# A change to a kernel

A Trainium2 kernel in Tile for eight cores. Each change is traced through the code before it is run; then its result is given, and at the end why.

## The inputs

From the reference program:

~~~python
kernel_name = 'mk_sandwich_d1_jaxref_r4_9d045a'
~~~

The reference program's inputs, by name, type and shape, before any split over the cores:

~~~text
L0_attn_x: bfloat16 [8, 1024, 256]
L0_attn_W_in: bfloat16 [1024, 256]
L0_attn_conv_w: bfloat16 [512, 1, 4]
L0_attn_conv_b: bfloat16 [512]
L0_attn_Wx: bfloat16 [96, 512]
L0_attn_Wdt: bfloat16 [512, 64]
L0_attn_b_dt: bfloat16 [512]
L0_attn_A_log: bfloat16 [512, 16]
L0_attn_Dp: bfloat16 [512]
L0_attn_conv_w_b: bfloat16 [512, 1, 4]
L0_attn_conv_b_b: bfloat16 [512]
L0_attn_Wx_b: bfloat16 [96, 512]
L0_attn_Wdt_b: bfloat16 [512, 64]
L0_attn_b_dt_b: bfloat16 [512]
L0_attn_A_log_b: bfloat16 [512, 16]
L0_attn_Dp_b: bfloat16 [512]
L0_attn_W_out: bfloat16 [256, 512]
L0_ffn_router_w: bfloat16 [256, 8]
L0_ffn_router_b: bfloat16 [8]
L0_ffn_sw1: bfloat16 [256, 512]
L0_ffn_sb1: bfloat16 [512]
L0_ffn_sw2: bfloat16 [512, 256]
L0_ffn_sb2: bfloat16 [256]
L0_ffn_rw1: bfloat16 [8, 256, 512]
L0_ffn_rb1: bfloat16 [8, 512]
L0_ffn_rw2: bfloat16 [8, 512, 256]
L0_ffn_rb2: bfloat16 [8, 256]
~~~

## The kernel

This version passes the check below.

~~~python
import concourse.tile as tile
import concourse.bass as bass
from concourse.bass import AP
from concourse import mybir
F32 = mybir.dt.float32
BF = mybir.dt.bfloat16
I32 = mybir.dt.int32
ACT = mybir.ActivationFunctionType
OP = mybir.AluOpType
ENG = mybir.EngineType
T, D, ED, EB, N, E, H = 1024, 256, 512, 4, 16, 8, 512
HF = 512
SEGS = [(0, 0, 512), (1, 512, 512), (0, 512, 256), (1, 256, 256), (0, 768, 256), (1, 0, 256)]
EPS = 1e-5
def input_shard_spec():
    return {"L0_attn_x": (("core_a", "core_b", "hbm"), None, None)}
def kernel(tc: tile.TileContext, ins: dict, outs: list) -> None:
    nc = tc.nc
    V, S, G, PE, SP = nc.vector, nc.scalar, nc.gpsimd, nc.tensor, nc.sync
    i = {k[3:]: v for k, v in ins.items()}
    out = outs[0]
    import contextlib
    ctx = contextlib.ExitStack()
    with ctx:
        cst = ctx.enter_context(tc.sbuf_pool(name="cst", bufs=1))
        wk = ctx.enter_context(tc.sbuf_pool(name="wk", bufs=2))
        dr = ctx.enter_context(tc.tile_pool(name="dr", bufs=1, space=bass.MemoryType.DRAM))
        ps = ctx.enter_context(tc.psum_pool(name="ps", bufs=1))
        ovp = ctx.enter_context(tc.sbuf_pool(name="ov", bufs=1))
        ov_at = [0]
        class Ov:
            def tile(self, shape, dt, name):
                n = 2 if dt == BF else 4
                for v in shape[1:]:
                    n *= v
                o = ov_at[0]
                ov_at[0] = o + (n + 31) // 32 * 32
                return ovp.tile(list(shape), dt, name=name, offset=o)
        ov = Ov()
        def mt(name="m", dt=F32, shape=(128, 512)):
            return ps.tile(list(shape), dt, name=name, tag="m", bufs=3)
        ident = cst.tile([128, 128], BF, name="ident")
        G.memset(ident[:], 1.0)
        G.affine_select(out=ident[:], in_=ident[:], compare_op=OP.is_equal, fill=0.0, base=0,
                        pattern=[[-1, 128]], channel_multiplier=1)
        xs = cst.tile([128, 8, 256], BF, name="xs")
        xr = i["attn_x"][0].rearrange("(a p) d -> p a d", p=128)
        SP.dma_start(out=xs[:, 0:4, :], in_=xr[:, 0:4, :])
        wi_raw = ov.tile([128, 8, 256], BF, name="wi_raw")
        wir = i["attn_W_in"].rearrange("(a p) d -> p a d", p=128)
        S.dma_start(out=wi_raw[:, 0:4, :], in_=wir[:, 0:4, :])
        SP.dma_start(out=xs[:, 4:8, :], in_=xr[:, 4:8, :])
        cw, cb, wx_raw, wdt_raw, bdt, alog, dp = [], [], [], [], [], [], []
        for d in range(2):
            sfx = "_b" if d else ""
            q = SP if d == 0 else S
            t = cst.tile([128, 4, 4], BF, name=f"cw{d}")
            q.dma_start(out=t[:], in_=i["attn_conv_w" + sfx].rearrange("(a p) o k -> p a (o k)", p=128))
            cw.append(t)
            t = cst.tile([128, 4], BF, name=f"cb{d}")
            q.dma_start(out=t[:], in_=i["attn_conv_b" + sfx].rearrange("(a p) -> p a", p=128))
            cb.append(t)
            t = ov.tile([96, 512], BF, name=f"wxr{d}")
            q.dma_start(out=t[:], in_=i["attn_Wx" + sfx][:, :])
            wx_raw.append(t)
            t = ov.tile([128, 4, 64], BF, name=f"wdtr{d}")
            q.dma_start(out=t[:], in_=i["attn_Wdt" + sfx].rearrange("(a p) r -> p a r", p=128))
            wdt_raw.append(t)
            t = cst.tile([128, 4], BF, name=f"bdt{d}")
            q.dma_start(out=t[:], in_=i["attn_b_dt" + sfx].rearrange("(a p) -> p a", p=128))
            bdt.append(t)
            t = cst.tile([128, 4, 16], BF, name=f"alog{d}")
            q.dma_start(out=t[:], in_=i["attn_A_log" + sfx].rearrange("(a p) n -> p a n", p=128))
            alog.append(t)
            t = cst.tile([128, 4], BF, name=f"dp{d}")
            q.dma_start(out=t[:], in_=i["attn_Dp" + sfx].rearrange("(a p) -> p a", p=128))
            dp.append(t)
        S.dma_start(out=wi_raw[:, 4:8, :], in_=wir[:, 4:8, :])
        wo_raw = ov.tile([128, 2, 512], BF, name="wo_raw")
        S.dma_start(out=wo_raw[:], in_=i["attn_W_out"].rearrange("(a p) e -> p a e", p=128))
        zz = cst.tile([128, 128], BF, name="zz")
        V.memset(zz[:], 0.0)
        zd = [dr.tile([128, 16, 128], BF, name=f"zd{k}") for k in range(4)]
        for k in range(4):
            SP.dma_start(out=zd[k][:], in_=zz[:].unsqueeze(1).to_broadcast([128, 16, 128]))
        cdr = [dr.tile([16, T], BF, name=f"cdr{d}") for d in range(2)]
        fw = {}
        rwt = cst.tile([128, 2, 8], BF, name="rwt")
        brow1 = cst.tile([128, 512], BF, name="brow1")
        brow2 = cst.tile([128, 256], BF, name="brow2")
        browr = cst.tile([128, 8], BF, name="browr")
        def load_ffn():
            w1 = fw["w1"] = ovp.tile([128, 9, 2, 512], BF, name="w1", offset=0)
            w2 = fw["w2"] = ovp.tile([128, 9, 4, 256], BF, name="w2", offset=9 * 2048)
            for t in (brow1, brow2, browr):
                V.memset(t[:], 0.0)
            for e in range(8):
                SP.dma_start(out=w1[:, e], in_=i["ffn_rw1"][e].rearrange("(k p) h -> p k h", p=128))
                SP.dma_start(out=w2[:, e], in_=i["ffn_rw2"][e].rearrange("(k p) h -> p k h", p=128))
            SP.dma_start(out=w1[:, 8], in_=i["ffn_sw1"].rearrange("(k p) h -> p k h", p=128))
            SP.dma_start(out=w2[:, 8], in_=i["ffn_sw2"].rearrange("(k p) h -> p k h", p=128))
            SP.dma_start(out=rwt[:], in_=i["ffn_router_w"].rearrange("(k p) h -> p k h", p=128))
            SP.dma_start(out=brow1[0:8, :], in_=i["ffn_rb1"][:, :])
            SP.dma_start(out=brow1[8:9, :], in_=i["ffn_sb1"][:].unsqueeze(0))
            SP.dma_start(out=brow2[0:8, :], in_=i["ffn_rb2"][:, :])
            SP.dma_start(out=brow2[8:9, :], in_=i["ffn_sb2"][:].unsqueeze(0))
            SP.dma_start(out=browr[0:1, :], in_=i["ffn_router_b"][:].unsqueeze(0))
        def rsqrt(var_ap, k, nm):
            ve = wk.tile([128, k], F32, name=f"ve_{nm}")
            y = wk.tile([128, k], F32, name=f"ry_{nm}")
            t = wk.tile([128, k], F32, name=f"rt_{nm}")
            V.tensor_scalar(ve[:], var_ap, EPS, None, OP.add)
            V.tensor_scalar(y[:].bitcast(I32), ve[:].bitcast(I32), -0.5, 1597463007.0, OP.mult, OP.add)
            for _ in range(3):
                V.scalar_tensor_tensor(t[:], y[:], -0.5, ve[:], OP.mult, OP.mult)
                V.tensor_tensor(t[:], t[:], y[:], OP.mult)
                V.scalar_tensor_tensor(y[:], t[:], 1.5, y[:], OP.add, OP.mult)
            return y
        def meanvar(aps, nm):
            k = len(aps)
            mv = wk.tile([128, k, 2], F32, name=f"mv_{nm}")
            for j, ap in enumerate(aps):
                st = wk.tile([128, 6], F32, name=f"st_{nm}")
                V.bn_stats(st[:], ap)
                V.bn_aggr(mv[:, j, :], st[:])
            return mv
        wiT = ov.tile([128, 2, 1024], BF, name="wiT")
        wxT = [ov.tile([128, 4, 96], BF, name=f"wxT{d}") for d in range(2)]
        wdtT = [ov.tile([64, 512], BF, name=f"wdtT{d}") for d in range(2)]
        woT = cst.tile([128, 4, 256], BF, name="woT")
        def tr_win(half):
            p = mt("ptr", BF, (128, 2, 4, 128))
            for m in range(4):
                for k in range(2):
                    PE.transpose(p[:, k, m, :], wi_raw[:, half * 4 + m, k * 128:(k + 1) * 128], ident[:])
            V.tensor_copy(wiT[:, :, half * 512:(half + 1) * 512], p[:].rearrange("p k m c -> p k (m c)"))
        def tr_wx(d):
            p = mt("ptr", BF, (128, 4, 96))
            for k in range(4):
                PE.transpose(p[:, k, :], wx_raw[d][:, k * 128:(k + 1) * 128], ident[0:96, 0:96])
            V.tensor_copy(wxT[d][:, :, 0:64], p[:, :, 0:64])
            V.tensor_copy(wxT[d][:, :, 64:80], p[:, :, 80:96])
            V.tensor_copy(wxT[d][:, :, 80:96], p[:, :, 64:80])
            p2 = mt("ptr", BF, (64, 4, 128))
            for k in range(4):
                PE.transpose(p2[:, k, :], wdt_raw[d][:, k, :], ident[:])
            V.tensor_copy(wdtT[d][:], p2[:].rearrange("p k c -> p (k c)"))
        def tr_wo():
            p = mt("ptr", BF, (128, 4, 2, 128))
            for a in range(2):
                for k in range(4):
                    PE.transpose(p[:, k, a, :], wo_raw[:, a, k * 128:(k + 1) * 128], ident[:])
            S.mul(woT[:], p[:].rearrange("p k a c -> p k (a c)"), 0.5)
        xnT = ov.tile([128, 2, T], BF, name="xnT")
        xfp = ov.tile([128, 4, T + 6], BF, name="xfp")
        sz = cst.tile([128, 4, T], BF, name="sz")
        V.memset(xfp[:, :, 0:3], 0.0)
        V.memset(xfp[:, :, T + 3:T + 6], 0.0)
        def ln1(half):
            mv = meanvar([xs[:, half * 4 + j, :] for j in range(4)], "h")
            rs = rsqrt(mv[:, :, 1], 4, "h")
            nm = wk.tile([128, 4], F32, name="nm_h")
            V.scalar_tensor_tensor(nm[:], mv[:, :, 0], -1.0, rs[:], OP.mult, OP.mult)
            p = mt("ptr", BF, (128, 2, 512))
            for j in range(4):
                xn = wk.tile([128, 256], BF, name="xn", bufs=3)
                V.tensor_scalar(xn[:], xs[:, half * 4 + j, :], rs[:, j:j + 1], nm[:, j:j + 1], OP.mult, OP.add)
                for k in range(2):
                    PE.transpose(p[:, k, j * 128:(j + 1) * 128], xn[:, k * 128:(k + 1) * 128], ident[:])
            S.copy(xnT[:, :, half * HF:(half + 1) * HF], p[:])
        def inproj(m, half):
            p = mt("pin")
            for k in range(2):
                PE.matmul(p[:], wiT[:, k, m * 128:(m + 1) * 128], xnT[:, k, half * HF:(half + 1) * HF],
                          start=(k == 0), stop=(k == 1))
            return p
        def inproj_x(half):
            for m in range(4):
                p = inproj(m, half)
                (V.tensor_copy if m % 2 else S.copy)(xfp[:, m, 3 + half * HF:3 + (half + 1) * HF], p[:])
        def inproj_z(half):
            for m in range(4):
                p = inproj(4 + m, half)
                S.activation(sz[:, m, half * HF:(half + 1) * HF], p[:], ACT.Silu)
        cd = [ov.tile([128, 4, 4, 128], BF, name=f"cd{d}") for d in range(2)]
        dd = cst.tile([128, 2, 4, 128], BF, name="dd")
        negA = [cst.tile([128, 4, 16], F32, name=f"negA{d}") for d in range(2)]
        def mk_diag(d):
            eng = V if d == 0 else G
            for b in range(4):
                for k in range(4):
                    eng.tensor_tensor(cd[d][:, b, k, :], ident[:], cw[d][:, b, k:k + 1].to_broadcast([128, 128]), OP.mult)
            for b in range(4):
                G.tensor_tensor(dd[:, d, b, :], ident[:], dp[d][:, b:b + 1].to_broadcast([128, 128]), OP.mult)
            S.activation(negA[d][:], alog[d][:], ACT.Exp)
            V.tensor_scalar(negA[d][:], negA[d][:], -1.0, None, OP.mult)
        xc = [cst.tile([128, 4, T], BF, name=f"xc{d}") for d in range(2)]
        dl = {}
        uT = {}
        bdg = {}
        def head(d, half):
            hs = slice(half * HF, (half + 1) * HF)
            for b in range(4):
                p = mt("pconv")
                for k in range(4):
                    o = half * HF + (k if d == 0 else 6 - k)
                    PE.matmul(p[:], cd[d][:, b, k, :], xfp[:, b, o:o + HF], start=(k == 0), stop=(k == 3))
                S.activation(xc[d][:, b, hs], p[:], ACT.Silu, bias=cb[d][:, b:b + 1])
                yield
            p = mt("pdbc", F32, (80, 512))
            for k in range(4):
                PE.matmul(p[:], wxT[d][:, k, 0:80], xc[d][:, k, hs], start=(k == 0), stop=(k == 3))
            pb = mt("pB", F32, (128, 4, 16))
            for tb in range(4):
                for k in range(4):
                    PE.matmul(pb[:, tb, :], xc[d][:, k, half * HF + tb * 128: half * HF + (tb + 1) * 128],
                              wxT[d][:, k, 80:96], start=(k == 0), stop=(k == 3))
            drT = wk.tile([80, 512], BF, name="drT")
            S.copy(drT[:], p[:])
            bt = wk.tile([128, 4, 16], BF, name="bt")
            V.tensor_copy(bt[:], pb[:])
            yield
            SP.dma_start(out=cdr[d][:, hs], in_=drT[64:80, :])
            for tb in range(4):
                z = zd[tb]
                ap = z[:]
                dg = AP(tensor=ap.tensor, offset=ap.offset, ap=[[16 * 128 + 1, 128], [128, 16], [1, 1]])
                SP.dma_start(out=dg, in_=bt[:, tb, :].unsqueeze(2))
                bd = wk.tile([128, 16, 128], BF, name="bdg", bufs=8)
                SP.dma_start(out=bd[:], in_=z[:])
                bdg[(d, half * 4 + tb)] = bd
            yield
            dlt = wk.tile([128, 4, HF], BF, name="dl", bufs=3)
            dl[(d, half)] = dlt
            for b in range(4):
                p = mt("pdt")
                PE.matmul(p[:], wdtT[d][:, b * 128:(b + 1) * 128], drT[0:64, :], start=True, stop=True)
                S.activation(dlt[:, b, :], p[:], ACT.Softplus, bias=bdt[d][:, b:b + 1])
                yield
            us = []
            for b in range(4):
                u = wk.tile([128, 512], BF, name="u", bufs=4)
                V.tensor_tensor(u[:], dlt[:, b, :], xc[d][:, b, hs], OP.mult)
                us.append(u)
            for tb in range(4):
                p = mt("puT", BF, (128, 512))
                for b in range(4):
                    PE.transpose(p[:, b * 128:(b + 1) * 128], us[b][:, tb * 128:(tb + 1) * 128], ident[:])
                ut = wk.tile([128, 512], BF, name="uT", bufs=12)
                uT[(d, half * 4 + tb)] = ut
                V.tensor_copy(ut[:], p[:])
                yield
        hc = [cst.tile([128, 4, 16], F32, name=f"hc{d}") for d in range(2)]
        groups = []
        for si, (d, t0, TC) in enumerate(SEGS):
            nper = 1024 // TC
            for b in range(4):
                for g in range(16 // nper):
                    groups.append((si, d, t0, TC, b, g, nper))
        NG = len(groups)
        st = [dict() for _ in range(NG)]
        yps = {}
        ygs = {}
        seen = [False, False]
        def dma_c(n):
            si, d, t0, TC, b, g, nper = groups[n]
            c = wk.tile([128, nper, TC], BF, name="crep", bufs=5)
            SP.dma_start(out=c[:], in_=cdr[d][g * nper:(g + 1) * nper, t0:t0 + TC].unsqueeze(0).to_broadcast([128, nper, TC]))
            st[n]["c"] = c
        def exps(n):
            si, d, t0, TC, b, g, nper = groups[n]
            a = wk.tile([128, nper, TC], BF, name="dA", bufs=6)
            for j in range(nper):
                k = g * nper + j
                S.activation(a[:, j, :], dl[(d, t0 // HF)][:, b, t0 % HF:t0 % HF + TC], ACT.Exp, scale=negA[d][:, b, k:k + 1])
            st[n]["a"] = a
        def bx(n):
            si, d, t0, TC, b, g, nper = groups[n]
            p = ps.tile([128, nper, TC], F32, name="bx", tag="bx", bufs=2)
            nb = max(1, 512 // TC)
            for q in range(nper // nb):
                for tb in range(TC // 128):
                    gt = t0 // 128 + tb
                    PE.matmul(p[:, q * nb:(q + 1) * nb, tb * 128:(tb + 1) * 128],
                              uT[(d, gt)][:, b * 128:(b + 1) * 128],
                              bdg[(d, gt)][:, g * nper + q * nb: g * nper + (q + 1) * nb, :],
                              start=True, stop=True)
            st[n]["bx"] = p
        def scan(n):
            si, d, t0, TC, b, g, nper = groups[n]
            a, p = st[n]["a"], st[n]["bx"]
            h = wk.tile([128, nper, TC], BF, name="h", bufs=4)
            first = si < 2
            for j in range(nper):
                k = g * nper + j
                sl = (slice(None), j, slice(None)) if d == 0 else (slice(None), j, slice(None, None, -1))
                ini = 0.0 if first else hc[d][:, b, k:k + 1]
                V.tensor_tensor_scan(h[sl], a[sl], p[sl], ini, OP.mult, OP.add)
            if si < 4:
                e = TC - 1 if d == 0 else 0
                V.tensor_copy(hc[d][:, b, g * nper:(g + 1) * nper], h[:, :, e])
            st[n]["h"] = h
        def cmul(n):
            si, d, t0, TC, b, g, nper = groups[n]
            gg = wk.tile([128, nper, TC], BF, name="G", bufs=4)
            G.tensor_tensor(gg[:], st[n]["h"][:], st[n]["c"][:], OP.mult)
            st[n]["g"] = gg
        def nsum(n):
            si, d, t0, TC, b, g, nper = groups[n]
            second = si >= 2
            if g == 0:
                yp = ps.tile([128, TC], F32, name="yp", tag="y", bufs=1)
                yps[(si, b)] = yp
                PE.matmul(yp[:], dd[:, d, b, :], xc[d][:, b, t0:t0 + TC], start=True, stop=False)
                if second:
                    PE.matmul(yp[:], ident[:], xc[1 - d][:, b, t0:t0 + TC], start=False, stop=False)
            yp = yps[(si, b)]
            last = (g + 1) * nper == 16
            for j in range(nper):
                PE.matmul(yp[:], ident[:], st[n]["g"][:, j, :], start=False, stop=(last and j == nper - 1))
            st[n].clear()
            if last:
                if not second:
                    S.copy(xc[d][:, b, t0:t0 + TC], yp[:])
                else:
                    if b == 0:
                        ygs[si] = wk.tile([128, 4, 256], BF, name="yg")
                    V.tensor_tensor(ygs[si][:, b, :], yp[:], sz[:, b, t0:t0 + TC], OP.mult)
        def ffn(si):
            d, t0, TC = SEGS[si]
            yg = ygs[si]
            pa = mt("pa", F32, (128, 2, 256))
            for tb in range(2):
                for k in range(4):
                    PE.matmul(pa[:, tb, :], yg[:, k, tb * 128:(tb + 1) * 128], woT[:, k, :], start=(k == 0), stop=(k == 3))
            yield
            mv = meanvar([pa[:, tb, :] for tb in range(2)], "a")
            rs = rsqrt(mv[:, :, 1], 2, "a")
            nm = wk.tile([128, 2], F32, name="nm_a")
            V.scalar_tensor_tensor(nm[:], mv[:, :, 0], -1.0, rs[:], OP.mult, OP.mult)
            yield
            x1 = wk.tile([128, 2, 256], F32, name="x1")
            for tb in range(2):
                V.scalar_tensor_tensor(x1[:, tb, :], pa[:, tb, :], rs[:, tb:tb + 1], xs[:, t0 // 128 + tb, :], OP.mult, OP.add)
            mv2 = meanvar([x1[:, tb, :] for tb in range(2)], "b")
            rs2 = rsqrt(mv2[:, :, 1], 2, "b")
            nm2 = wk.tile([128, 2], F32, name="nm_b")
            V.scalar_tensor_tensor(nm2[:], mv2[:, :, 0], -1.0, rs2[:], OP.mult, OP.mult)
            yield
            pt = mt("pt", BF, (128, 2, 256))
            xT = wk.tile([128, 2, 256], BF, name="xT")
            for tb in range(2):
                xn2 = wk.tile([128, 256], BF, name="xn2")
                S.activation(xn2[:], x1[:, tb, :], ACT.Identity, scale=rs2[:, tb:tb + 1], bias=nm2[:, tb:tb + 1])
                for k in range(2):
                    PE.transpose(pt[:, k, tb * 128:(tb + 1) * 128], xn2[:, k * 128:(k + 1) * 128], ident[:])
            S.copy(xT[:], pt[:])
            yield
            pr = mt("pr", F32, (128, 2, 8))
            for tb in range(2):
                for k in range(2):
                    PE.matmul(pr[:, tb, :], xT[:, k, tb * 128:(tb + 1) * 128], rwt[:, k, :], start=(k == 0), stop=False)
                PE.matmul(pr[:, tb, :], ident[:, 0:1].to_broadcast([128, 128]), browr[:], start=False, stop=True)
            lg = wk.tile([128, 2, 8], F32, name="lg")
            V.tensor_copy(lg[:], pr[:])
            top = wk.tile([128, 2, 8], F32, name="top")
            ex = wk.tile([128, 2, 8], F32, name="ex")
            sm = wk.tile([128, 2], F32, name="sm")
            nmx = wk.tile([128, 2], F32, name="nmx")
            w = wk.tile([128, 2, 8], F32, name="w")
            for tb in range(2):
                V.max(top[:, tb, :], lg[:, tb, :])
            V.tensor_scalar(nmx[:], top[:, :, 0], -1.0, None, OP.mult)
            for tb in range(2):
                S.activation(ex[:, tb, :], lg[:, tb, :], ACT.Exp, bias=nmx[:, tb:tb + 1], accum_out=sm[:, tb:tb + 1])
            yield
            V.reciprocal(sm[:], sm[:])
            for tb in range(2):
                V.scalar_tensor_tensor(w[:, tb, :], lg[:, tb, :], top[:, tb, 1:2], ex[:, tb, :], OP.is_ge, OP.mult)
                V.tensor_scalar(w[:, tb, :], w[:, tb, :], sm[:, tb:tb + 1], None, OP.mult)
            yield
            acc = wk.tile([128, 2, 256], F32, name="acc")
            order = [8] + list(range(8))
            hh = {}
            def up(e):
                h1 = wk.tile([128, 4, 256], BF, name="h1", bufs=2)
                for hp in range(2):
                    p = mt("pu", F32, (128, 2, 256))
                    for q in range(2):
                        hb = hp * 2 + q
                        for k in range(2):
                            PE.matmul(p[:, q, :], fw["w1"][:, e, k, hb * 128:(hb + 1) * 128], xT[:, k, :], start=(k == 0), stop=False)
                        PE.matmul(p[:, q, :], brow1[:, hb * 128:(hb + 1) * 128], ident[:, e:e + 1].to_broadcast([128, 256]), start=False, stop=True)
                    S.activation(h1[:, hp * 2:hp * 2 + 2, :], p[:], ACT.Gelu)
                hh[e] = h1
            def down(e):
                h1 = hh.pop(e)
                p = mt("po", F32, (128, 2, 256))
                for tb in range(2):
                    for hb in range(4):
                        PE.matmul(p[:, tb, :], h1[:, hb, tb * 128:(tb + 1) * 128], fw["w2"][:, e, hb, :], start=(hb == 0), stop=False)
                    PE.matmul(p[:, tb, :], ident[:, e:e + 1].to_broadcast([128, 128]), brow2[:], start=False, stop=True)
                if e == 8:
                    S.copy(acc[:], p[:])
                else:
                    for tb in range(2):
                        V.scalar_tensor_tensor(acc[:, tb, :], p[:, tb, :], w[:, tb, e:e + 1], acc[:, tb, :], OP.mult, OP.add)
            for n, e in enumerate(order):
                up(e)
                if n >= 1:
                    down(order[n - 1])
                yield
            down(order[-1])
            mv3 = meanvar([acc[:, tb, :] for tb in range(2)], "c")
            rs3 = rsqrt(mv3[:, :, 1], 2, "c")
            nm3 = wk.tile([128, 2], F32, name="nm_c")
            V.scalar_tensor_tensor(nm3[:], mv3[:, :, 0], -1.0, rs3[:], OP.mult, OP.mult)
            V.tensor_tensor(nm3[:], nm3[:], nm[:], OP.add)
            mine = wk.tile([128, 2, 256], BF, name="mine")
            for tb in range(2):
                o1 = wk.tile([128, 256], F32, name="o1")
                V.scalar_tensor_tensor(o1[:], acc[:, tb, :], rs3[:, tb:tb + 1], x1[:, tb, :], OP.mult, OP.add)
                S.activation(mine[:, tb, :], o1[:], ACT.Identity, bias=nm3[:, tb:tb + 1])
            yield
            every = wk.tile([128, 8, 512], BF, name="every", bufs=1)
            with tc.collective(replica_groups=[list(range(8))], shared_outs=[every[:]], sems=1) as cc:
                (recv,) = cc.sems
                inc = cc.remote_dma_broadcast_einops(every[:], mine[:].rearrange("p a d -> p (a d)"), remote_sem=recv, repeat="R p f -> S p R f")
                cc.wait_inc(recv, inc, acquire=[every[:]])
            for tb in range(2):
                SP.dma_start(out=out[:, t0 + tb * 128:t0 + (tb + 1) * 128, :].rearrange("r p d -> p r d"),
                             in_=every[:].rearrange("p r (a d) -> p r a d", a=2)[:, :, tb, :])
            yield
        def drain(g):
            for _ in g:
                pass
        tr_win(0)
        ln1(0)
        mk_diag(0)
        inproj_x(0)
        tr_wx(0)
        ln1(1)
        inproj_x(1)
        drain(head(0, 0))
        tr_win(1)
        mk_diag(1)
        tr_wx(1)
        def rest():
            yield from head(1, 1)
            inproj_z(0)
            yield
            inproj_z(1)
            yield
            tr_wo()
            yield
        def rest2():
            yield from head(0, 1)
            yield from head(1, 0)
            load_ffn()
            yield
        import collections
        bg = collections.deque()
        bg.append((rest(), 26))
        LAG_C, LAG_A, LAG_B = 4, 3, 1
        LAG_S = 3
        credit = 0.0
        for n in range(-LAG_C, NG + LAG_S):
            if 0 <= n < NG:
                si, d, t0, TC, b, g, nper = groups[n]
                if b == 0 and g == 0:
                    if si == 1:
                        bg.append((rest2(), 26))
            if bg:
                it, steps = bg[0]
                for _ in range(1):
                    try:
                        next(it)
                    except StopIteration:
                        bg.popleft()
                        break
            k = n + LAG_C
            if 0 <= k < NG:
                dma_c(k)
            k = n + LAG_A
            if 0 <= k < NG:
                exps(k)
            k = n + LAG_B
            if 0 <= k < NG:
                bx(k)
            if 0 <= n < NG:
                scan(n)
                cmul(n)
            k = n - LAG_S
            if 0 <= k < NG:
                nsum(k)
                si, d, t0, TC, b, g, nper = groups[k]
                if si >= 2 and b == 3 and (g + 1) * nper == 16:
                    bg.append((ffn(si), 16))
        while bg:
            drain(bg.popleft()[0])
~~~

## The check

Each version is built for the chip and then run in the instruction-level simulator with its race detector on. The run must end, and the outputs must be finite and agree with the reference within bounds. A version can fail by a data race, a semaphore race, a deadlock, NaN or inf, wrong values, a read of memory that it has not written, or a refusal by the build. The simulator fills memory that was never written with NaN and refuses most reads of bytes that still belong to an earlier tile. Tile gives a tile its slot at its first write; tiles of one tag take their slots in the order in which the code first writes them, while other ready work may be reordered; a deadlock over slots is found when the kernel is built. The race detector takes semaphore waits and drains, with what follows from them, as order. Queue order serves between TensorE's matmuls and transposes, except in the row-tile case below; on another engine it does not order a compute instruction's write after an earlier compute instruction's read, whatever the distance. It also counts as data races, when nothing orders them, two engines on one PSUM bank and 32-partition quadrant, reads included; two matmuls from different row tiles of one tiling mode into one bank and quadrant; and two Pool instructions in which different Q7 cores both read or both write the same 16 partitions, the cores being counted from each operand's start partition. A wait on an engine's compute instruction covers its earlier compute instructions. Most reads of SBUF or PSUM bytes last written under another tensor's name are refused, padding included.

## Change 1, to the kernel above

~~~diff
--- before.py
+++ after.py
@@ -94,28 +94,27 @@
             w2 = fw["w2"] = ovp.tile([128, 9, 4, 256], BF, name="w2", offset=9 * 2048)
             for t in (brow1, brow2, browr):
                 V.memset(t[:], 0.0)
+            SP.dma_start(out=w1[:, 8], in_=i["ffn_sw1"].rearrange("(k p) h -> p k h", p=128))
+            SP.dma_start(out=w2[:, 8], in_=i["ffn_sw2"].rearrange("(k p) h -> p k h", p=128))
             for e in range(8):
                 SP.dma_start(out=w1[:, e], in_=i["ffn_rw1"][e].rearrange("(k p) h -> p k h", p=128))
                 SP.dma_start(out=w2[:, e], in_=i["ffn_rw2"][e].rearrange("(k p) h -> p k h", p=128))
-            SP.dma_start(out=w1[:, 8], in_=i["ffn_sw1"].rearrange("(k p) h -> p k h", p=128))
-            SP.dma_start(out=w2[:, 8], in_=i["ffn_sw2"].rearrange("(k p) h -> p k h", p=128))
             SP.dma_start(out=rwt[:], in_=i["ffn_router_w"].rearrange("(k p) h -> p k h", p=128))
             SP.dma_start(out=brow1[0:8, :], in_=i["ffn_rb1"][:, :])
             SP.dma_start(out=brow1[8:9, :], in_=i["ffn_sb1"][:].unsqueeze(0))
             SP.dma_start(out=brow2[0:8, :], in_=i["ffn_rb2"][:, :])
             SP.dma_start(out=brow2[8:9, :], in_=i["ffn_sb2"][:].unsqueeze(0))
             SP.dma_start(out=browr[0:1, :], in_=i["ffn_router_b"][:].unsqueeze(0))
+        epsc = cst.tile([128, 1], F32, name="epsc")
+        V.memset(epsc[:], EPS)
         def rsqrt(var_ap, k, nm):
-            ve = wk.tile([128, k], F32, name=f"ve_{nm}")
+            t = wk.tile([128, k], F32, name=f"rt_{nm}")
             y = wk.tile([128, k], F32, name=f"ry_{nm}")
-            t = wk.tile([128, k], F32, name=f"rt_{nm}")
-            V.tensor_scalar(ve[:], var_ap, EPS, None, OP.add)
-            V.tensor_scalar(y[:].bitcast(I32), ve[:].bitcast(I32), -0.5, 1597463007.0, OP.mult, OP.add)
-            for _ in range(3):
-                V.scalar_tensor_tensor(t[:], y[:], -0.5, ve[:], OP.mult, OP.mult)
-                V.tensor_tensor(t[:], t[:], y[:], OP.mult)
-                V.scalar_tensor_tensor(y[:], t[:], 1.5, y[:], OP.add, OP.mult)
+            S.activation(t[:], var_ap, ACT.Ln, bias=epsc[:])
+            S.activation(y[:], t[:], ACT.Exp, scale=-0.5)
             return y
+        def main_tables():
+            S.preload_act_table_set("natural_log_exp_and_others")
         def meanvar(aps, nm):
             k = len(aps)
             mv = wk.tile([128, k, 2], F32, name=f"mv_{nm}")
@@ -206,7 +205,9 @@
                     o = half * HF + (k if d == 0 else 6 - k)
                     PE.matmul(p[:], cd[d][:, b, k, :], xfp[:, b, o:o + HF], start=(k == 0), stop=(k == 3))
                 S.activation(xc[d][:, b, hs], p[:], ACT.Silu, bias=cb[d][:, b:b + 1])
-                yield
+                if b == 3:
+                    main_tables()
+                yield b < 3
             p = mt("pdbc", F32, (80, 512))
             for k in range(4):
                 PE.matmul(p[:], wxT[d][:, k, 0:80], xc[d][:, k, hs], start=(k == 0), stop=(k == 3))
@@ -215,42 +216,49 @@
                 for k in range(4):
                     PE.matmul(pb[:, tb, :], xc[d][:, k, half * HF + tb * 128: half * HF + (tb + 1) * 128],
                               wxT[d][:, k, 80:96], start=(k == 0), stop=(k == 3))
+            yield False
             drT = wk.tile([80, 512], BF, name="drT")
             S.copy(drT[:], p[:])
             bt = wk.tile([128, 4, 16], BF, name="bt")
             V.tensor_copy(bt[:], pb[:])
-            yield
             SP.dma_start(out=cdr[d][:, hs], in_=drT[64:80, :])
             for tb in range(4):
                 z = zd[tb]
                 ap = z[:]
                 dg = AP(tensor=ap.tensor, offset=ap.offset, ap=[[16 * 128 + 1, 128], [128, 16], [1, 1]])
                 SP.dma_start(out=dg, in_=bt[:, tb, :].unsqueeze(2))
-                bd = wk.tile([128, 16, 128], BF, name="bdg", bufs=8)
-                SP.dma_start(out=bd[:], in_=z[:])
-                bdg[(d, half * 4 + tb)] = bd
-            yield
+            yield False
             dlt = wk.tile([128, 4, HF], BF, name="dl", bufs=3)
             dl[(d, half)] = dlt
             for b in range(4):
                 p = mt("pdt")
                 PE.matmul(p[:], wdtT[d][:, b * 128:(b + 1) * 128], drT[0:64, :], start=True, stop=True)
                 S.activation(dlt[:, b, :], p[:], ACT.Softplus, bias=bdt[d][:, b:b + 1])
-                yield
+                if b == 3:
+                    main_tables()
+                if b == 1:
+                    yield True
+            yield False
+            for tb in range(4):
+                bd = wk.tile([128, 16, 128], BF, name="bdg", bufs=8)
+                SP.dma_start(out=bd[:], in_=zd[tb][:])
+                bdg[(d, half * 4 + tb)] = bd
             us = []
             for b in range(4):
                 u = wk.tile([128, 512], BF, name="u", bufs=4)
                 V.tensor_tensor(u[:], dlt[:, b, :], xc[d][:, b, hs], OP.mult)
                 us.append(u)
+            yield False
             for tb in range(4):
                 p = mt("puT", BF, (128, 512))
                 for b in range(4):
                     PE.transpose(p[:, b * 128:(b + 1) * 128], us[b][:, tb * 128:(tb + 1) * 128], ident[:])
                 ut = wk.tile([128, 512], BF, name="uT", bufs=12)
                 uT[(d, half * 4 + tb)] = ut
-                V.tensor_copy(ut[:], p[:])
-                yield
-        hc = [cst.tile([128, 4, 16], F32, name=f"hc{d}") for d in range(2)]
+                S.copy(ut[:], p[:])
+                if tb % 2:
+                    yield False
+        hc = [cst.tile([128, 4, 16], BF, name=f"hc{d}") for d in range(2)]
         groups = []
         for si, (d, t0, TC) in enumerate(SEGS):
             nper = 1024 // TC
@@ -269,36 +277,54 @@
             st[n]["c"] = c
         def exps(n):
             si, d, t0, TC, b, g, nper = groups[n]
-            a = wk.tile([128, nper, TC], BF, name="dA", bufs=6)
+            a = wk.tile([128, nper, TC], BF, name="dA", bufs=8)
             for j in range(nper):
                 k = g * nper + j
                 S.activation(a[:, j, :], dl[(d, t0 // HF)][:, b, t0 % HF:t0 % HF + TC], ACT.Exp, scale=negA[d][:, b, k:k + 1])
             st[n]["a"] = a
+        def carry(n):
+            si, d, t0, TC, b, g, nper = groups[n]
+            if si < 2:
+                return
+            a = st[n]["a"]
+            f = 0 if d == 0 else TC - 1
+            t = wk.tile([128, nper], BF, name="cy", bufs=4)
+            G.tensor_tensor(t[:], a[:, :, f], hc[d][:, b, g * nper:(g + 1) * nper], OP.mult)
+            G.memset(a[:, :, f:f + 1], 0.0)
+            st[n]["cy"] = t
         def bx(n):
             si, d, t0, TC, b, g, nper = groups[n]
             p = ps.tile([128, nper, TC], F32, name="bx", tag="bx", bufs=2)
             nb = max(1, 512 // TC)
+            f = 0 if d == 0 else TC - 1
             for q in range(nper // nb):
                 for tb in range(TC // 128):
                     gt = t0 // 128 + tb
+                    cy = si >= 2 and f // 128 == tb
                     PE.matmul(p[:, q * nb:(q + 1) * nb, tb * 128:(tb + 1) * 128],
                               uT[(d, gt)][:, b * 128:(b + 1) * 128],
                               bdg[(d, gt)][:, g * nper + q * nb: g * nper + (q + 1) * nb, :],
-                              start=True, stop=True)
+                              start=True, stop=not cy)
+                    if cy:
+                        PE.matmul(p[:, q * nb:(q + 1) * nb, f], ident[:], st[n]["cy"][:, q * nb:(q + 1) * nb],
+                                  start=False, stop=True)
             st[n]["bx"] = p
         def scan(n):
             si, d, t0, TC, b, g, nper = groups[n]
             a, p = st[n]["a"], st[n]["bx"]
             h = wk.tile([128, nper, TC], BF, name="h", bufs=4)
-            first = si < 2
-            for j in range(nper):
-                k = g * nper + j
-                sl = (slice(None), j, slice(None)) if d == 0 else (slice(None), j, slice(None, None, -1))
-                ini = 0.0 if first else hc[d][:, b, k:k + 1]
-                V.tensor_tensor_scan(h[sl], a[sl], p[sl], ini, OP.mult, OP.add)
+            if si < 2:
+                for j in range(nper):
+                    sl = (slice(None), j, slice(None)) if d == 0 else (slice(None), j, slice(None, None, -1))
+                    V.tensor_tensor_scan(h[sl], a[sl], p[sl], 0.0, OP.mult, OP.add)
+            else:
+                fl = [x[:].rearrange("p a b -> p (a b)") for x in (h, a, p)]
+                if d == 1:
+                    fl = [x[:, ::-1] for x in fl]
+                V.tensor_tensor_scan(fl[0], fl[1], fl[2], 0.0, OP.mult, OP.add)
             if si < 4:
                 e = TC - 1 if d == 0 else 0
-                V.tensor_copy(hc[d][:, b, g * nper:(g + 1) * nper], h[:, :, e])
+                SP.dma_start(out=hc[d][:, b, g * nper:(g + 1) * nper].unsqueeze(2), in_=h[:, :, e:e + 1])
             st[n]["h"] = h
         def cmul(n):
             si, d, t0, TC, b, g, nper = groups[n]
@@ -333,20 +359,20 @@
             for tb in range(2):
                 for k in range(4):
                     PE.matmul(pa[:, tb, :], yg[:, k, tb * 128:(tb + 1) * 128], woT[:, k, :], start=(k == 0), stop=(k == 3))
-            yield
+            yield False
             mv = meanvar([pa[:, tb, :] for tb in range(2)], "a")
             rs = rsqrt(mv[:, :, 1], 2, "a")
+            yield False
             nm = wk.tile([128, 2], F32, name="nm_a")
             V.scalar_tensor_tensor(nm[:], mv[:, :, 0], -1.0, rs[:], OP.mult, OP.mult)
-            yield
             x1 = wk.tile([128, 2, 256], F32, name="x1")
             for tb in range(2):
                 V.scalar_tensor_tensor(x1[:, tb, :], pa[:, tb, :], rs[:, tb:tb + 1], xs[:, t0 // 128 + tb, :], OP.mult, OP.add)
             mv2 = meanvar([x1[:, tb, :] for tb in range(2)], "b")
             rs2 = rsqrt(mv2[:, :, 1], 2, "b")
+            yield False
             nm2 = wk.tile([128, 2], F32, name="nm_b")
             V.scalar_tensor_tensor(nm2[:], mv2[:, :, 0], -1.0, rs2[:], OP.mult, OP.mult)
-            yield
             pt = mt("pt", BF, (128, 2, 256))
             xT = wk.tile([128, 2, 256], BF, name="xT")
             for tb in range(2):
@@ -354,13 +380,14 @@
                 S.activation(xn2[:], x1[:, tb, :], ACT.Identity, scale=rs2[:, tb:tb + 1], bias=nm2[:, tb:tb + 1])
                 for k in range(2):
                     PE.transpose(pt[:, k, tb * 128:(tb + 1) * 128], xn2[:, k * 128:(k + 1) * 128], ident[:])
+            yield False
             S.copy(xT[:], pt[:])
-            yield
             pr = mt("pr", F32, (128, 2, 8))
             for tb in range(2):
                 for k in range(2):
                     PE.matmul(pr[:, tb, :], xT[:, k, tb * 128:(tb + 1) * 128], rwt[:, k, :], start=(k == 0), stop=False)
                 PE.matmul(pr[:, tb, :], ident[:, 0:1].to_broadcast([128, 128]), browr[:], start=False, stop=True)
+            yield False
             lg = wk.tile([128, 2, 8], F32, name="lg")
             V.tensor_copy(lg[:], pr[:])
             top = wk.tile([128, 2, 8], F32, name="top")
@@ -373,17 +400,16 @@
             V.tensor_scalar(nmx[:], top[:, :, 0], -1.0, None, OP.mult)
             for tb in range(2):
                 S.activation(ex[:, tb, :], lg[:, tb, :], ACT.Exp, bias=nmx[:, tb:tb + 1], accum_out=sm[:, tb:tb + 1])
-            yield
+            yield False
             V.reciprocal(sm[:], sm[:])
             for tb in range(2):
                 V.scalar_tensor_tensor(w[:, tb, :], lg[:, tb, :], top[:, tb, 1:2], ex[:, tb, :], OP.is_ge, OP.mult)
-                V.tensor_scalar(w[:, tb, :], w[:, tb, :], sm[:, tb:tb + 1], None, OP.mult)
-            yield
+            V.tensor_tensor(w[:], w[:], sm[:].unsqueeze(2).to_broadcast([128, 2, 8]), OP.mult)
             acc = wk.tile([128, 2, 256], F32, name="acc")
             order = [8] + list(range(8))
             hh = {}
             def up(e):
-                h1 = wk.tile([128, 4, 256], BF, name="h1", bufs=2)
+                h1 = wk.tile([128, 4, 256], BF, name="h1", bufs=4)
                 for hp in range(2):
                     p = mt("pu", F32, (128, 2, 256))
                     for q in range(2):
@@ -405,14 +431,23 @@
                 else:
                     for tb in range(2):
                         V.scalar_tensor_tensor(acc[:, tb, :], p[:, tb, :], w[:, tb, e:e + 1], acc[:, tb, :], OP.mult, OP.add)
-            for n, e in enumerate(order):
-                up(e)
-                if n >= 1:
-                    down(order[n - 1])
-                yield
-            down(order[-1])
+            pend = []
+            for b3 in range(3):
+                for j in range(3):
+                    e = order[b3 * 3 + j]
+                    up(e)
+                    if j == 2:
+                        main_tables()
+                    if pend:
+                        down(pend.pop(0))
+                    yield j < 2
+                pend += order[b3 * 3:b3 * 3 + 3]
+            while pend:
+                down(pend.pop(0))
+                yield False
             mv3 = meanvar([acc[:, tb, :] for tb in range(2)], "c")
             rs3 = rsqrt(mv3[:, :, 1], 2, "c")
+            yield False
             nm3 = wk.tile([128, 2], F32, name="nm_c")
             V.scalar_tensor_tensor(nm3[:], mv3[:, :, 0], -1.0, rs3[:], OP.mult, OP.mult)
             V.tensor_tensor(nm3[:], nm3[:], nm[:], OP.add)
@@ -421,73 +456,93 @@
                 o1 = wk.tile([128, 256], F32, name="o1")
                 V.scalar_tensor_tensor(o1[:], acc[:, tb, :], rs3[:, tb:tb + 1], x1[:, tb, :], OP.mult, OP.add)
                 S.activation(mine[:, tb, :], o1[:], ACT.Identity, bias=nm3[:, tb:tb + 1])
-            yield
-            every = wk.tile([128, 8, 512], BF, name="every", bufs=1)
-            with tc.collective(replica_groups=[list(range(8))], shared_outs=[every[:]], sems=1) as cc:
-                (recv,) = cc.sems
-                inc = cc.remote_dma_broadcast_einops(every[:], mine[:].rearrange("p a d -> p (a d)"), remote_sem=recv, repeat="R p f -> S p R f")
-                cc.wait_inc(recv, inc, acquire=[every[:]])
+            q = si - 2
+            inc = cc.remote_dma_broadcast_einops(every[q][:], mine[:].rearrange("p a d -> p (a d)"), remote_sem=cc.sems[q], repeat="R p f -> S p R f")
+            cc.wait_inc(cc.sems[q], inc, acquire=[every[q][:]])
+            for _ in range(4):
+                yield False
             for tb in range(2):
                 SP.dma_start(out=out[:, t0 + tb * 128:t0 + (tb + 1) * 128, :].rearrange("r p d -> p r d"),
-                             in_=every[:].rearrange("p r (a d) -> p r a d", a=2)[:, :, tb, :])
-            yield
+                             in_=every[q][:].rearrange("p r (a d) -> p r a d", a=2)[:, :, tb, :])
+            yield False
         def drain(g):
             for _ in g:
                 pass
+        every = [dr.tile([128, 8, 512], BF, name=f"every{q}") for q in range(4)]
+        main_tables()
+        cc = ctx.enter_context(tc.collective(replica_groups=[list(range(8))], shared_outs=[t[:] for t in every], sems=4))
+        ctx.enter_context(tc.manual_schedule())
         tr_win(0)
         ln1(0)
         mk_diag(0)
         inproj_x(0)
         tr_wx(0)
-        ln1(1)
-        inproj_x(1)
         drain(head(0, 0))
-        tr_win(1)
-        mk_diag(1)
-        tr_wx(1)
         def rest():
+            ln1(1)
+            mk_diag(1)
+            yield False
+            inproj_x(1)
+            yield False
+            tr_win(1)
+            tr_wx(1)
+            yield False
             yield from head(1, 1)
-            inproj_z(0)
-            yield
-            inproj_z(1)
-            yield
+            for q in range(2):
+                for m in range(4):
+                    p = inproj(4 + m, q)
+                    S.activation(sz[:, m, q * HF:(q + 1) * HF], p[:], ACT.Silu)
+                    if q == 1 and m == 3:
+                        main_tables()
+                    if m % 2:
+                        yield not (q == 1 and m == 3)
             tr_wo()
-            yield
+            yield False
         def rest2():
             yield from head(0, 1)
+        def rest3():
             yield from head(1, 0)
             load_ffn()
-            yield
+            yield False
         import collections
-        bg = collections.deque()
-        bg.append((rest(), 26))
-        LAG_C, LAG_A, LAG_B = 4, 3, 1
-        LAG_S = 3
+        bg = collections.deque([rest()])
+        LAG_C, LA, LAG_S = 4, 5, 3
+        cur = [0]
+        hold = [False]
+        def emit_exps(upto, most):
+            while cur[0] <= min(upto, NG - 1) and most > 0:
+                exps(cur[0])
+                cur[0] += 1
+                most -= 1
+        def bg_step():
+            while bg:
+                try:
+                    hold[0] = next(bg[0])
+                    return True
+                except StopIteration:
+                    bg.popleft()
+            hold[0] = False
+            return False
+        for k in range(LAG_C):
+            dma_c(k)
+        emit_exps(1, 2)
+        bx(0)
         credit = 0.0
-        for n in range(-LAG_C, NG + LAG_S):
-            if 0 <= n < NG:
+        for n in range(0, NG + LAG_S):
+            if n < NG:
                 si, d, t0, TC, b, g, nper = groups[n]
-                if b == 0 and g == 0:
-                    if si == 1:
-                        bg.append((rest2(), 26))
-            if bg:
-                it, steps = bg[0]
-                for _ in range(1):
-                    try:
-                        next(it)
-                    except StopIteration:
-                        bg.popleft()
-                        break
-            k = n + LAG_C
-            if 0 <= k < NG:
-                dma_c(k)
-            k = n + LAG_A
-            if 0 <= k < NG:
-                exps(k)
-            k = n + LAG_B
-            if 0 <= k < NG:
-                bx(k)
-            if 0 <= n < NG:
+                if b == 0 and g == 0 and si == 1:
+                    bg.append(rest2())
+                if b == 0 and g == 0 and si == 2:
+                    bg.append(rest3())
+                if n + LAG_C < NG:
+                    dma_c(n + LAG_C)
+                emit_exps(n + 2, 3)
+                if not hold[0]:
+                    emit_exps(n + LA, 2)
+                if n + 1 < NG:
+                    carry(n + 1)
+                    bx(n + 1)
                 scan(n)
                 cmul(n)
             k = n - LAG_S
@@ -495,6 +550,10 @@
                 nsum(k)
                 si, d, t0, TC, b, g, nper = groups[k]
                 if si >= 2 and b == 3 and (g + 1) * nper == 16:
-                    bg.append((ffn(si), 16))
-        while bg:
-            drain(bg.popleft()[0])
+                    bg.append(ffn(si))
+            credit += 1.35 if n > 64 else 1.0
+            while credit >= 1.0:
+                credit -= 1.0
+                bg_step()
+        while bg_step():
+            pass
~~~

### Trace

Step 1. Hunks in order.
- `load_ffn`: the expert-8 DMAs move first.
- `rsqrt`: the VectorE iteration becomes `ACT.Ln` with `bias=epsc[:]`, then `ACT.Exp`. `epsc` is new, and `main_tables` preloads a table set.
- `head`: yields carry booleans, the `bdg` loads move after Softplus, and the `uT` copy goes to ScalarE.
- `hc` becomes BF. `dA` goes to 8 buffers.
- New `carry`, tag `cy` with 4 buffers. `bx` gains an accumulating matmul at column `f`. `scan` is flattened for `si >= 2`. `hc` is written by DMA.
- `ffn`: yields move, `w` is normalised by one broadcast multiply, `h1` has 4 buffers, and `down` runs from a `pend` list.
- `every` becomes four DRAM tiles with one collective and four semaphores, entered before the main work. `tc.manual_schedule()` is entered too.
- Driver: new order, `rest3`, `emit_exps`, `bg_step`.

Step 2. Is `epsc` legal and written? `V.memset(epsc[:], EPS)` precedes every use. It is a [128,1] bias operand, which ACTIVATE takes. `var_ap` is [128,k] fp32, t = ln(var+eps), y = exp(-0.5 t). Variance is non-negative, so the logarithm is finite. The ScalarE page puts Exp error at hundreds of ULP, far below bf16 steps.

Step 3. Does `head(0, 0)` read `xfp` columns not yet written, now that `inproj_x(1)` is in `rest`? For d=0, half=0, `o` runs 0 to 3 and reads columns 0 to 514. Columns 0:3 are memset and 3:515 come from `inproj_x(0)`. `head(1, 1)` reads `o` = 518 down to 515, up to column 1029; `rest` runs `ln1(1)`, `inproj_x(1)`, `mk_diag(1)`, `tr_wx(1)` first. Input projection for m<4 needs only `tr_win(0)`. All written.

Step 4. Are head products ready? Groups: 32, 32, then 16 four times, so NG=128. A head has 4+1+1+1+1+1+2 = 11 yields.
- `rest` makes 3, then 11, so head(1,1) is done by about trip 13. Group 32 is first wanted by exps at trip 27.
- `rest2` enters at trip 32 and ends near 43. Group 64 is wanted at 59.
- `rest3` enters at 64: one step there, then 1.35 a trip for 65 to 74, 14 steps in all. Group 80 is wanted by exps at 75, by `dma_c` at 76 and by `bx` at 79.

No dictionary key or byte is missing, and `load_ffn` comes in the queue before any `ffn`.

Step 5. Slots. The fourth `dl` (3 buffers) takes that of (0,0), last read by exps(31). `bdg` (8): head(0,1) writes near trip 40, after bx(31) at trip 30; head(1,0) near 71, after bx(63) at 62. `crep`: groups n to n+4, five. `dA`: n to n+5, six of eight. `G`: n-3 to n, four. `cy`: one or two. `h1`: three pending plus one rising is four, and `down` then pops one. `yg` for si=4 starts at trip 102, while ffn(2) read its own near 83; si=5 starts at 118 and ffn(3) starts near 100. Every reuse waits on work already written.

Step 6. PSUM: tag m has 3 banks, `bx` two tiles of 4 KiB (4 banks), `y` one: 8, unchanged. In `ffn`, `pa`, `pt` and `pr` fit three slots, since `pa` is last read for `x1`, and only one generator advances at a time.

Step 7. Does the carry matmul survive the bits? TC=256, nper=4, nb=2, so each `q` fills exactly one 2 KiB bank. For d=0, f=0: tb=0 writes with `start=True`, setting bits on its columns; the carry with `start=False` adds at columns 0 and 256 of the bank; tb=1 then clears bits, not data. For d=1, f=255: tb=1 writes, then the carry adds. The PSUM page gives that add-where-set behaviour, so the sum is bx + a·h_prev. TensorE writes land in issue order.

Step 8. Is the flattened scan right? `a[:, :, f:f+1]` is zero, so each row restarts: state = 0·prev + (bx + carry). Forward rows start at 0. The reversed flat order meets b=255 first in every row, which is `f`. Initial 0.0 is finite. The PSUM operand spans two adjacent banks of one tile, and the advanced page allows one instruction to read several banks. Only one operand is in PSUM.

Step 9. Hazards on `a`: exps(n+1) on ScalarE, then `G.tensor_tensor` reads column f, then `G.memset` overwrites it. The write after read on Pool is not covered by queue order. Both accesses are to the same Tile tile, so it is a tracked dependency that Tile turns into a semaphore wait. The old `rsqrt` had the same shape on VectorE (`y` read, then written). `emit_exps(n + 2, 3)` guarantees that exps(n+1) is written before `carry(n + 1)`.

Step 10. `hc`: is every slice written before carry reads it? si=0 fills `hc[0]` in slices of 2 from h column 511; si=2 reads slices of 4 at trips 63 and on. si=1 fills `hc[1]` with e=0 for si=3; si=2 and si=3 refill for si=4 and si=5, 32 groups later. The DMA is BF to BF, so no cast needs the software path. Rounding the product to bf16 costs about 2^-9 relative on one term, small against bf16 `h`.

Step 11. `zd`: the diagonal write and whole read are split by yields. Another head could overwrite between, but the queue runs one generator to its end, so the next head's diagonal follows these reads.

Step 12. Space: `dA` +4096, `h1` +4096, `every` -8192 bytes; `hc` falls 256, the `ve` tiles go, `cy` and `epsc` add little. About level.

Step 13. Collective. Each `q = si - 2` has its own DRAM tile and semaphore, waited on once with its own `inc`, so no increment of another round can meet the wait. Only that broadcast writes `every[q]`, and the `out` DMA reads after the acquire. A remote DMA into HBM is a known form. `mine` has two slots for four rounds, and reuse two rounds later rests on Tile tracking the broadcast's read. How the long-lived context treats ordinary instructions, and what `manual_schedule` checks, is not printed.

Step 14. Deadlock in written order? SP: `dma_c(n+4)` waits on cmul(n-1), then the `hc` DMA on scan(n). Pool: `carry(n+1)` waits on exps(n+1), then cmul(n). Every edge points to earlier text. The cores run the same program, and each sends before it waits.

Step 15. `ffn` values: the shared expert 8 pops first, so `S.copy(acc[:], p[:])` starts `acc`; experts 0 to 7 add after. The `sm` broadcast matches [128,2,8].

Step 16. Weighing: no fault was followed to failure. The riskiest new access is the carry add into PSUM with the zeroed column; `start=False` right after the covering `start=True` closes it. The remaining doubt is the builder's handling of the wide collective and manual order. The forecast is a pass.

Verdict before the run: it passes the check (chance of passing: 77 in 100).

### Result

The version passed the check.

## Why change 1 passed

A near version deadlocked:

~~~text
concourse.bass_interp.DeadlockException: Deadlock detected!
Tile bdg_2038 (needed by I-2039, InstDMACopy from kernel.py::244) is waiting for a slot of tag 'bdg' (without tag= or offset=, a tile's tag is its name) of pool 'wk' (bufs=8); all of that tag's slots are held by bdg_1676, bdg_1678, bdg_1680, bdg_1682, bdg_872, bdg_874, bdg_876, bdg_878.
Tile h_2213 (needed by I-2214, InstTensorScalarPtr from kernel.py::319) is waiting for a slot of tag 'h' (without tag= or offset=, a tile's tag is its name) of pool 'wk' (bufs=4); all of that tag's slots are held by h_2068, h_2104, h_2140, h_2191.
[cut]
~~~

From that version to this one:

~~~diff
--- before.py
+++ after.py
@@ -95,9 +95,9 @@
             for t in (brow1, brow2, browr):
                 V.memset(t[:], 0.0)
+            SP.dma_start(out=w1[:, 8], in_=i["ffn_sw1"].rearrange("(k p) h -> p k h", p=128))
+            SP.dma_start(out=w2[:, 8], in_=i["ffn_sw2"].rearrange("(k p) h -> p k h", p=128))
             for e in range(8):
                 SP.dma_start(out=w1[:, e], in_=i["ffn_rw1"][e].rearrange("(k p) h -> p k h", p=128))
                 SP.dma_start(out=w2[:, e], in_=i["ffn_rw2"][e].rearrange("(k p) h -> p k h", p=128))
-            SP.dma_start(out=w1[:, 8], in_=i["ffn_sw1"].rearrange("(k p) h -> p k h", p=128))
-            SP.dma_start(out=w2[:, 8], in_=i["ffn_sw2"].rearrange("(k p) h -> p k h", p=128))
             SP.dma_start(out=rwt[:], in_=i["ffn_router_w"].rearrange("(k p) h -> p k h", p=128))
             SP.dma_start(out=brow1[0:8, :], in_=i["ffn_rb1"][:, :])
@@ -501,4 +501,5 @@
         def rest2():
             yield from head(0, 1)
+        def rest3():
             yield from head(1, 0)
             load_ffn()
@@ -533,4 +534,6 @@
                 if b == 0 and g == 0 and si == 1:
                     bg.append(rest2())
+                if b == 0 and g == 0 and si == 2:
+                    bg.append(rest3())
                 if n + LAG_C < NG:
                     dma_c(n + LAG_C)
~~~

The easiest place to break is the `bdg` ring: `wk.tile([128, 16, 128], BF, name="bdg", bufs=8)` holds two heads, four tiles each. In code order the heads are (0,0), (1,1), (0,1), (1,0), so head(1,0) must take the slots of (1,1), whose last reader is bx(63), written at trip 62.

In the passing version, `if b == 0 and g == 0 and si == 2: bg.append(rest3())` holds head(1,0) back until trip 64. Its `bdg` loads are its ninth step, about trip 70, so every reader that must free a slot is already written.

The near version ran head(1,0) inside `rest2`, directly after head(0,1). By count its `bdg` loads were written at the end of trip 51, after bx(52) but before bx(53) to bx(63). The message shows bdg_2038 waiting while two sets of four hold the tag, likely (0,1) as bdg_1676 to bdg_1682 and (1,1) as bdg_872 to bdg_878. With written order kept, later DMAs on SP sit behind that copy, among them the `hc` copies, which read `h`. The `crep` loads for groups 52 to 55 were written before it, but the `hc` copies of those groups were not, so their four `h` tiles are not freed. That fits h_2213 waiting on four tiles all numbered after bdg_2038, and bx(63) is never reached. The rest of the cycle is cut from the message.

The deciding rule, from the code and message: with written order kept, a slot's last reader must be written before the write that reuses it, where that reader depends, directly or not, on work queued behind that write. The build found the cycle, so no program reached a chip.

The trace in hindsight. The forecast was right. Steps 4 and 5 decided it: the recount gives rest3's `bdg` loads at trip 70, against "near 71", and bx(63) at trip 62. Step 14's list leaves out the `bdg` edge, but step 5 had closed it.

Step 13 is false in "waited on once": `cc.wait_inc` only declares the count and executes nothing; the later reads of `every[q]` wait for it. Its conclusion stands.

Step 9 rested on Tile tracking the memset after the read under `manual_schedule`, and step 13 left the long-lived collective open; the pass settles both for the simulator only.

To carry over. When a kernel keeps written order and moves a producer that reuses a ring of slots, find the trip of the last reader of the slot it takes and check that the new load is written after it, especially where a shared DMA queue also feeds the consumers.
